# A change to a kernel

A Trainium2 kernel in Tile. Each change is traced through the code before it is run; then its result is given, and at the end why.

## The reference

~~~python
import numpy as np
import jax
import jax.numpy as jnp
def _softmax(x, axis=-1):
    return jax.nn.softmax(x, axis=axis)
def _gelu(x):
    return jax.nn.gelu(x, approximate=True)
def _silu(x):
    return jax.nn.silu(x)
def _sigmoid(x):
    return jax.nn.sigmoid(x)
def _layernorm(x, axis=-1, eps=1e-05):
    m = jnp.mean(x, axis=axis, keepdims=True)
    v = jnp.var(x, axis=axis, keepdims=True)
    return (x - m) / jnp.sqrt(v + eps)
def _scatter_add(tgt, idx, src, axis=0):
    return tgt.at[idx].add(src)
def _segment_sum(src, seg, n):
    return jax.ops.segment_sum(src, seg, n)
kernel_name = 'mk_seq_preln_d1_jaxref_r2_91e817'
def setup_inputs(seed: int=0):
    np.random.seed(seed)
    _w = jnp.asarray
    def _L0_attn_setup():
        import jax, jax.numpy as jnp
        import numpy as np
        import math
        PHI = (1 + math.sqrt(5)) / 2
        TABLE_SIZE = 2048
        TWO_PI = 2.0 * math.pi
        _ang = np.arange(TABLE_SIZE, dtype=np.float32) * (TWO_PI / TABLE_SIZE)
        SIN_T = jnp.asarray(np.sin(_ang))
        COS_T = jnp.asarray(np.cos(_ang))
        def lookup_sin_cos(theta):
            pos = theta / TWO_PI % 1.0 * TABLE_SIZE
            i0f = jnp.floor(pos)
            frac = pos - i0f
            i0 = i0f.astype(jnp.int32) % TABLE_SIZE
            i1 = (i0 + 1) % TABLE_SIZE
            s = SIN_T[i0] * (1.0 - frac) + SIN_T[i1] * frac
            c = COS_T[i0] * (1.0 - frac) + COS_T[i1] * frac
            return (s, c)
        key = jax.random.key(seed)
        ks = jax.random.split(key, 8)
        B, S, D, H = (2, 1024, 512, 16)
        dh = D // H
        return {'x': jax.random.normal(ks[0], (B, S, D), dtype=jnp.float32), 'w_q': jax.random.normal(ks[1], (H, dh), dtype=jnp.float32) * 0.02, 'b_q': jnp.zeros((H, dh), jnp.float32), 'phi_q': jnp.full((H, dh), PHI, jnp.float32), 'w_k': jax.random.normal(ks[2], (H, dh), dtype=jnp.float32) * 0.02, 'b_k': jnp.zeros((H, dh), jnp.float32), 'phi_k': jnp.full((H, dh), PHI, jnp.float32), 'w_v': jax.random.normal(ks[3], (H, dh), dtype=jnp.float32) * 0.02, 'b_v': jnp.zeros((H, dh), jnp.float32), 'w_out': jax.random.normal(ks[4], (D,), dtype=jnp.float32) * 0.02, 'b_out': jnp.zeros((D,), jnp.float32)}
    _L0_attn_in = _L0_attn_setup()
    def _L0_ffn_setup():
        import jax, jax.numpy as jnp
        import numpy as np
        E = 8
        K = 2
        CAPACITY_FACTOR = 1.25
        key = jax.random.key(seed)
        ks = jax.random.split(key, 4)
        B, T, C, H = (8, 1024, 512, 2048)
        x = jax.random.normal(ks[0], (B, T, C), jnp.float32)
        Wr = jax.random.normal(ks[1], (C, E), jnp.float32) * 0.02
        br = jnp.zeros((E,), jnp.float32)
        W1 = jax.random.normal(ks[2], (E, C, H), jnp.float32) * 0.02
        b1 = jnp.zeros((E, H), jnp.float32)
        W2 = jax.random.normal(ks[3], (E, H, C), jnp.float32) * 0.02
        b2 = jnp.zeros((E, C), jnp.float32)
        return {'x': x, 'Wr': Wr, 'br': br, 'W1': W1, 'b1': b1, 'W2': W2, 'b2': b2}
    _L0_ffn_in = _L0_ffn_setup()
    _d = {'L0_attn_x': _L0_attn_in['x'], 'L0_attn_w_q': _L0_attn_in['w_q'], 'L0_attn_b_q': _L0_attn_in['b_q'], 'L0_attn_phi_q': _L0_attn_in['phi_q'], 'L0_attn_w_k': _L0_attn_in['w_k'], 'L0_attn_b_k': _L0_attn_in['b_k'], 'L0_attn_phi_k': _L0_attn_in['phi_k'], 'L0_attn_w_v': _L0_attn_in['w_v'], 'L0_attn_b_v': _L0_attn_in['b_v'], 'L0_attn_w_out': _L0_attn_in['w_out'], 'L0_attn_b_out': _L0_attn_in['b_out'], 'L0_ffn_Wr': _L0_ffn_in['Wr'], 'L0_ffn_br': _L0_ffn_in['br'], 'L0_ffn_W1': _L0_ffn_in['W1'], 'L0_ffn_b1': _L0_ffn_in['b1'], 'L0_ffn_W2': _L0_ffn_in['W2'], 'L0_ffn_b2': _L0_ffn_in['b2']}
    _x0 = _d['L0_attn_x']
    _d['L0_attn_x'] = jax.random.normal(jax.random.fold_in(jax.random.key(seed), 1), (8, 1024, 512), dtype=_x0.dtype)
    del _x0
    return _d
def reference(L0_attn_x, L0_attn_w_q, L0_attn_b_q, L0_attn_phi_q, L0_attn_w_k, L0_attn_b_k, L0_attn_phi_k, L0_attn_w_v, L0_attn_b_v, L0_attn_w_out, L0_attn_b_out, L0_ffn_Wr, L0_ffn_br, L0_ffn_W1, L0_ffn_b1, L0_ffn_W2, L0_ffn_b2):
    def _L0_attn_ref(x, w_q, b_q, phi_q, w_k, b_k, phi_k, w_v, b_v, w_out, b_out):
        import jax, jax.numpy as jnp
        import numpy as np
        import math
        PHI = (1 + math.sqrt(5)) / 2
        TABLE_SIZE = 2048
        TWO_PI = 2.0 * math.pi
        _ang = np.arange(TABLE_SIZE, dtype=np.float32) * (TWO_PI / TABLE_SIZE)
        SIN_T = jnp.asarray(np.sin(_ang))
        COS_T = jnp.asarray(np.cos(_ang))
        def lookup_sin_cos(theta):
            pos = theta / TWO_PI % 1.0 * TABLE_SIZE
            i0f = jnp.floor(pos)
            frac = pos - i0f
            i0 = i0f.astype(jnp.int32) % TABLE_SIZE
            i1 = (i0 + 1) % TABLE_SIZE
            s = SIN_T[i0] * (1.0 - frac) + SIN_T[i1] * frac
            c = COS_T[i0] * (1.0 - frac) + COS_T[i1] * frac
            return (s, c)
        B, S, D = x.shape
        H, dh = w_q.shape
        scale = math.sqrt(2 * dh)
        t = jnp.arange(S, dtype=x.dtype).reshape(1, S, 1, 1)
        xh = x.reshape(B, S, H, dh)
        theta_q = xh / (1.0 + jnp.abs(w_q)) + b_q + t * phi_q
        sin_q, cos_q = lookup_sin_cos(theta_q)
        Q = jnp.concatenate([cos_q, sin_q], axis=-1)
        theta_k = xh / (1.0 + jnp.abs(w_k)) + b_k + t * phi_k
        sin_k, cos_k = lookup_sin_cos(theta_k)
        K = jnp.concatenate([cos_k, sin_k], axis=-1)
        theta_v = xh / (1.0 + jnp.abs(w_v)) + b_v
        sin_v, cos_v = lookup_sin_cos(theta_v)
        V = cos_v + sin_v
        scores = jnp.einsum('bqhd,bkhd->bhqk', Q, K) / scale
        causal = jnp.triu(jnp.ones((S, S), dtype=bool), k=1)
        scores = jnp.where(causal, -jnp.inf, scores)
        attn = jax.nn.softmax(scores, axis=-1)
        out = jnp.einsum('bhqk,bkhd->bqhd', attn, V).reshape(B, S, D)
        theta_out = out / (1.0 + jnp.abs(w_out)) + b_out
        sin_o, cos_o = lookup_sin_cos(theta_out)
        return cos_o + sin_o
    def _L0_ffn_ref(x, Wr, br, W1, b1, W2, b2):
        import jax, jax.numpy as jnp
        import numpy as np
        E = 8
        K = 2
        CAPACITY_FACTOR = 1.25
        B, T, C = x.shape
        cap = max(1, int(T / E * CAPACITY_FACTOR))
        probs = jax.nn.softmax(x @ Wr + br, axis=-1)
        topk_p, topk_e = jax.lax.top_k(probs, K)
        e_flat = topk_e.reshape(B, T * K)
        p_flat = topk_p.reshape(B, T * K)
        oh = jax.nn.one_hot(e_flat, E, dtype=jnp.int32)
        pos_all = jnp.cumsum(oh, axis=1) - oh
        pos = jnp.take_along_axis(pos_all, e_flat[:, :, None], axis=2)[:, :, 0]
        keep = pos < cap
        b_idx = jnp.arange(B)[:, None]
        flat_idx = (e_flat * B + b_idx) * cap + jnp.minimum(pos, cap - 1)
        x_rep = jnp.broadcast_to(x[:, :, None, :], (B, T, K, C)).reshape(B, T * K, C)
        buf = jnp.zeros((E * B * cap, C), x.dtype).at[flat_idx.reshape(-1)].add((x_rep * keep[:, :, None].astype(x.dtype)).reshape(-1, C))
        buf = buf.reshape(E, B * cap, C)
        h = jax.nn.relu(jnp.einsum('enc,ech->enh', buf, W1) + b1[:, None, :])
        y = jnp.einsum('enh,ehc->enc', h, W2) + b2[:, None, :]
        y_tok = y.reshape(E * B * cap, C)[flat_idx.reshape(-1)].reshape(B, T * K, C)
        y_tok = y_tok * (p_flat * keep.astype(x.dtype))[:, :, None]
        return y_tok.reshape(B, T, K, C).sum(axis=2)
    x = L0_attn_x
    x = x + _L0_attn_ref(_layernorm(x, axis=-1), L0_attn_w_q, L0_attn_b_q, L0_attn_phi_q, L0_attn_w_k, L0_attn_b_k, L0_attn_phi_k, L0_attn_w_v, L0_attn_b_v, L0_attn_w_out, L0_attn_b_out)
    x = x + _L0_ffn_ref(_layernorm(x, axis=-1), L0_ffn_Wr, L0_ffn_br, L0_ffn_W1, L0_ffn_b1, L0_ffn_W2, L0_ffn_b2)
    return x
~~~

## The kernel

This version passes the check below. Parts that the changes do not touch are left out, as marked.

~~~python
import math
from contextlib import ExitStack
import numpy as np
import concourse.bass as bass
import concourse.tile as tile
from concourse import mybir
from concourse.masks import make_identity
from concourse._compat import with_exitstack
F32 = mybir.dt.float32
I32 = mybir.dt.int32
BF16 = mybir.dt.bfloat16
AF = mybir.ActivationFunctionType
ALU = mybir.AluOpType
AX = mybir.AxisListType
PSUM = bass.MemoryType.PSUM
DRAM = bass.MemoryType.DRAM
P = 128
B, S, D = 8, 1024, 512
H, DH = 16, 32
NT = B * S
NTT = S // P
NCH = D // P
HPC = P // DH
E, HID, TOPK = 8, 2048, 2
CAP = int(S / E * 1.25)
SLOTS = B * CAP
JR = SLOTS // P
NSLOT = E * SLOTS
NHC = HID // P
EPS = 1e-5
TABLE = 2048
STEP = 2.0 * math.pi / TABLE
PER_RAD = TABLE / (2.0 * math.pi)
FINE = 2.0**16
FRACTION = 0xFFFF
TURN_SHIFT = 5
STEP_ACT = float(np.nextafter(np.float32(math.pi / 2.0**31), np.float32(0)))
COS_HALF = math.cos(STEP / 2)
LIFT = 2.0 / (2.0 * math.tan(STEP / 2)) ** 2
UNIT = COS_HALF / LIFT
SUM_SHIFT = TABLE / 8
# ... lines 42 to 47 stand in the diff
    ctx: ExitStack,
    tc: tile.TileContext,
    x,
    w_q,
    b_q,
    phi_q,
    w_k,
    b_k,
    phi_k,
    w_v,
    b_v,
    w_out,
    b_out,
    Wr,
    br,
    W1,
    b1,
    W2,
    b2,
    out,
):
    nc = tc.nc
    const = ctx.enter_context(tc.tile_pool(name="const", bufs=1))
    dram = ctx.enter_context(tc.tile_pool(name="dram", bufs=1, space=DRAM))
# ... lines 72 to 77 stand in the diff
    nc.vector.memset(quarter_c, math.pi / 2)
    split_c = const.tile([P, 1], F32, name="split_c")
# ... lines 80 to 87 stand in the diff
    nc.gpsimd.affine_select(
        out=before,
        in_=ones,
        compare_op=ALU.is_gt,
        fill=0.0,
        base=0,
        pattern=[[1, P]],
        channel_multiplier=-1,
    )
    future = const.tile([P, P], BF16, name="future")
    nc.vector.memset(future, 0.0)
    nc.gpsimd.affine_select(
        out=future,
        in_=future,
        compare_op=ALU.is_ge,
        fill=FUTURE,
        base=0,
# ... lines 105 to 115 stand in the diff
        allow_small_or_imprecise_dtypes=True,
    )
    e_row_low = const.tile([P, E], F32, name="e_row_low")
    nc.vector.tensor_scalar(e_row_low, e_row, float(E), None, ALU.subtract)
    dropped = const.tile([P, NTT, TOPK], F32, name="dropped")
    nc.gpsimd.iota(
# ... lines 122 to 129 stand in the diff
    vecs = const.tile([P, 6 * NCH], F32, name="vecs")
    inv_qk = const.tile([P, 2 * NCH], F32, name="inv_qk")
    def magnitude(t):
        nc.vector.scalar_tensor_tensor(t, t, -1.0, t, ALU.mult, ALU.max)
        nc.vector.tensor_scalar(t, t, 1.0, None, ALU.add)
        nc.vector.reciprocal(t, t)
    def wrap(t, spare):
        nc.vector.tensor_scalar(spare, t, ROUNDT, ROUNDT, ALU.add, ALU.subtract)
        nc.vector.tensor_tensor(t, t, spare, ALU.subtract)
    inv_v = const.tile([P, D], F32, name="inv_v")
    nc.sync.dma_start(inv_v, w_v.rearrange("h d -> (h d)").partition_broadcast(P))
    bias_v = const.tile([P, D], F32, name="bias_v")
    nc.sync.dma_start(bias_v, b_v.rearrange("h d -> (h d)").partition_broadcast(P))
    bias_o = const.tile([P, D], F32, name="bias_o")
    nc.sync.dma_start(bias_o, b_out.partition_broadcast(P))
    inv_o = const.tile([P, H // 2], F32, name="inv_o")
# ... lines 146 to 152 left out
    with tc.tile_pool(name="setup", bufs=1) as setup, tc.tile_pool(
        name="setup_ps", bufs=1, space=PSUM
    ) as setup_ps:
        vec_in = setup.tile([6 * NCH, P], F32, name="vec_in")
        for i, v in enumerate((w_q, w_k, b_q, b_k, phi_q, phi_k)):
            nc.sync.dma_start(
                vec_in[i * NCH : (i + 1) * NCH, :], v.rearrange("(c h) d -> c (h d)", h=HPC)
            )
        b1_in = setup.tile([E * NHC, P], F32, name="b1_in")
        nc.sync.dma_start(b1_in, b1.rearrange("e (c p) -> (e c) p", p=P))
        ps = setup_ps.tile([P, 6 * NCH], F32, name="ps_vec")
        nc.tensor.transpose(ps, vec_in, ident[: 6 * NCH, : 6 * NCH])
        nc.vector.tensor_copy(vecs, ps)
        ps = setup_ps.tile([P, P], F32, name="ps_b1")
        nc.tensor.transpose(ps, b1_in, ident)
        nc.vector.tensor_copy(b1_t, ps)
        wqk = vecs[:, : 2 * NCH]
        nc.vector.tensor_copy(inv_qk, wqk)
        magnitude(inv_qk)
        nc.vector.tensor_scalar(inv_qk, inv_qk, UNITS, None, ALU.mult)
        spare = setup.tile([P, D], F32, name="spare")
        magnitude(inv_v)
        nc.vector.tensor_scalar(inv_v, inv_v, UNITS, None, ALU.mult)
        for t in (bias_v, bias_o):
            nc.vector.tensor_scalar(t, t, UNITS, SUM_SHIFT * FINE, ALU.mult, ALU.add)
            wrap(t, spare)
        zero = setup.tile([P, D], F32, name="zero")
# ... lines 180 to 182 left out
        empty = setup.tile([P, E, JR, 2], I32, name="empty")
        nc.vector.memset(empty, 0)
        nc.gpsimd.iota(
            empty[:, :, :, 0], pattern=[[0, E], [0, JR]], base=NT, channel_multiplier=1
        )
        nc.sync.dma_start(
            slot_d[:NSLOT, :].rearrange("(e p j) c -> p e (j c)", e=E, p=P),
            empty.rearrange("p e j c -> p e (j c)"),
        )
    with ExitStack() as actx:
        actx.enter_context(
# ... lines 194 to 200 stand in the diff
        qkp = pool("qkp", 3)
        vp = pool("vp", 1)
        ep = pool("ep", 1)
        avp = pool("avp", 2)
        small = pool("small", 2)
        row2 = pool("row2", 2)
        ps_sc = pool("ps_sc", 2, space=PSUM)
        ps_av = pool("ps_av", 2, space=PSUM)
        ps_tr = pool("ps_tr", 2, space=PSUM)
        v_tiles = []
        for i in range(2):
            vt = vp.tile([P, NTT, HPC, 2 * DH], F32, name=f"v_{i}", tag=f"v_{i}")
            nc.vector.memset(vt[:, :, :, DH:], 0.0)
# ... lines 214 to 233 stand in the diff
                nc.sync.dma_start(
                    xt[:, 4 * h : 4 * h + 4, :], token_tiles(x[b])[:, 4 * h : 4 * h + 4, :]
                )
            st = small.tile([P, NTT, NCH, nc.vector.BN_STATS_DIM], F32, name="st_mid")
            mid_tiles[b] = (xt, st)
        def layernorm1(b, h):
            xt = xn_tiles[b][h]
            mv = small.tile([P, 4, nc.vector.BN_AGGR_DIM], F32, name="mv1")
            for t in range(4):
                st = small.tile([P, nc.vector.BN_STATS_DIM], F32, name="st")
# ... lines 244 to 249 stand in the diff
                    ALU.subtract, ALU.mult,
                )
        def split(p, r):
            nc.vector.tensor_scalar(r, p, TURN_SHIFT, None, ALU.logical_shift_left)
            nc.vector.tensor_scalar(p, p, FRACTION, None, ALU.bitwise_and)
        def square(f):
            nc.scalar.activation(f.bitcast(F32), f, AF.Square, bias=split_c, scale=1.0 / FINE)
        def sine(r):
            nc.scalar.activation(r.bitcast(F32), r, AF.Sin, scale=STEP_ACT)
        def times(out, f, s):
            nc.vector.scalar_tensor_tensor(out, f.bitcast(F32), LIFT, s, ALU.add, ALU.mult)
        bases = {}
        def load_base(n):
            b, c = divmod(n, NCH)
# ... lines 264 to 273 stand in the diff
            else:
                nc.sync.dma_start(p, base_d[c])
            bases[n] = p
        def qk_pre(n):
            b, c = divmod(n, NCH)
            base = bases.pop(n)
            p = qkt.tile([P, 2, S], I32, name="qk_f")
            r = qkt.tile([P, 2, S], I32, name="qk_r")
            for h in range(2):
                ps = ps_tr.tile([P, 4, P], F32, name="ps_t")
                for t in range(4):
                    nc.tensor.transpose(
                        ps[:, t, :], xn_tiles[b][h][:, t, c * P : (c + 1) * P], ident
                    )
                for i in range(2):
                    cols = (slice(None), i, slice(512 * h, 512 * (h + 1)))
                    nc.vector.scalar_tensor_tensor(
                        p[cols], ps.rearrange("p t q -> p (t q)"),
                        inv_qk[:, i * NCH + c : i * NCH + c + 1], base[cols], ALU.mult, ALU.add,
                    )
            split(p, r)
# ... lines 295 to 304 stand in the diff
            sine(r)
        def qk_post(st):
            c, f, s = st[0], st[1], st[2].bitcast(F32)
            times(c, f, c)
            times(s, f, s)
            pairs = []
            for pr in range(2):
                t = qkp.tile([P, 2, S], F32, name="qk")
                for a in range(2):
                    src = slice((2 * pr + a) * DH, (2 * pr + a + 1) * DH)
                    nc.sync.dma_start(t[a * 64 : a * 64 + DH, :, :], c[src, :, :])
                    nc.sync.dma_start(t[a * 64 + DH : a * 64 + 2 * DH, :, :], s[src, :, :])
                pairs.append(t)
            return pairs
        def by_token(t):
            return t.rearrange("p (t f) -> p t f", f=P)
        def along(row, c, n=NTT):
            return row[:, c * P : (c + 1) * P].unsqueeze(1).to_broadcast([P, n, P])
        def v_pre(n):
            b, c = divmod(n, NCH)
            t = trig.tile([P, S], F32, name="v_p", bufs=1)
            p = t.bitcast(I32)
            r = trig.tile([P, S], I32, name="t_r")
            for h in range(2):
                nc.vector.tensor_tensor(
                    by_token(t)[:, 4 * h : 4 * h + 4, :],
                    xn_tiles[b][h][:, :, c * P : (c + 1) * P], along(inv_v, c, 4), ALU.mult,
                )
            nc.vector.tensor_tensor(by_token(p), by_token(t), along(bias_v, c), ALU.add)
            split(p, r)
            return p, r
# ... lines 336 to 339 left out
        def o_pre(n, pos):
            c = n % NCH
            p = pos.bitcast(I32)
            r = trig.tile([P, S], I32, name="t_r")
            nc.vector.tensor_tensor(by_token(p), by_token(pos), along(bias_o, c), ALU.add)
            split(p, r)
            return p, r
        def o_post(n, st):
            f, s = st[0], st[1].bitcast(F32)
            b, ch = divmod(n, NCH)
            times(s, f, s)
            xt, stats = mid_tiles[b]
            xs = xt[:, :, ch * P : (ch + 1) * P]
            nc.vector.scalar_tensor_tensor(xs, by_token(s), SUM_UNIT, xs, ALU.mult, ALU.add)
            for t in range(NTT):
                nc.vector.bn_stats(stats[:, t, ch, :], xt[:, t, ch * P : (ch + 1) * P])
# ... lines 356 to 359 left out
        def scores(pair, h):
            es = []
            for kb, (q0, w) in enumerate(blocks(h)):
                ps = ps_sc.tile([P, 2, 512], F32, name="ps_s")
                own = kb >= 4 * h
                for a in range(2):
                    r = slice(a * 64, (a + 1) * 64)
                    nc.tensor.matmul(
                        ps[:, a, :w], lhsT=pair[r, 1, kb * P : (kb + 1) * P],
                        rhs=pair[r, 0, q0 : q0 + w], start=True, stop=not own,
                    )
                if own:
                    for a in range(2):
                        nc.tensor.matmul(
                            ps[:, a, :P], lhsT=ident_b, rhs=future, start=False, stop=True
                        )
                e = ep.tile([P, 2, w], F32, name=f"e_{w}", bufs=6 if w == 512 else 2)
                nc.scalar.activation(
                    e, ps[:, :, :w], AF.Exp, scale=UNIT * UNIT / math.sqrt(2 * DH)
                )
                es.append(e)
                yield es
        def attend(n, pr, h, es):
            vt = v_tiles[n % 2]
            av = ps_av.tile([P, 512], F32, name="av")
            for kb, (q0, w) in enumerate(blocks(h)):
                if kb:
                    yield
                for a in range(2):
                    nc.tensor.matmul(
                        av[a * 64 : (a + 1) * 64, q0 - 512 * h :], lhsT=vt[:, kb, 2 * pr + a, :],
                        rhs=es[kb][:, a, :], start=(kb == 0), stop=(kb == 4 * h + 3),
                    )
            av_sb = avp.tile([P, 512], F32, name="av_sb")
# ... lines 394 to 400 stand in the diff
                    try:
                        got = next(gens[i])
# ... lines 403 to 410 stand in the diff
                nc.tensor.transpose(ps[:, t, :], av_sb[:, t * P : (t + 1) * P], ident)
            av = ps.rearrange("p t (a f) -> p t a f", a=2)
            rec = small.tile([P, 4, 2, 1], F32, name="rec")
            nc.vector.reciprocal(rec, av[:, :, :, DH : DH + 1])
            dst = p.rearrange("p (t a d) -> p t a d", a=HPC, d=DH)
            nc.vector.tensor_tensor(
                dst[:, 4 * h : 4 * h + 4, 2 * pr : 2 * pr + 2, :], av[:, :, :, :DH],
                rec.to_broadcast([P, 4, 2, DH]), ALU.mult,
            )
        scatters = []
        def scatter_some(k):
            for _ in range(min(k, len(scatters))):
                idx, src = scatters.pop(0)
                nc.gpsimd.indirect_dma_start(
                    out=slot_d, out_offset=bass.IndirectOffsetOnAxis(ap=idx, axis=0),
                    in_=src, in_offset=None,
                )
        def router(b):
            xt, stats = mid_tiles[b]
            nc.sync.dma_start(token_tiles(out[b * S : (b + 1) * S, :]), xt)
            mv = small.tile([P, NTT, nc.vector.BN_AGGR_DIM], F32, name="mv")
            for t in range(NTT):
                nc.vector.bn_aggr(mv[:, t, :], stats[:, t, :, :].rearrange("p c s -> p (c s)"))
            rstd = inverse_root(mv[:, :, 1], "rstd")
# ... lines 435 to 466 stand in the diff
            def t2(name):
                return small.tile([P, NTT], F32, name=name)
            def each(t):
                return t.unsqueeze(2).to_broadcast([P, NTT, E])
            def every(t):
                return t.unsqueeze(1).to_broadcast([P, NTT, E])
# ... lines 473 to 478 stand in the diff
            TT(prob, prob, each(top), ALU.mult)
            gate = small.tile([P, NTT, TOPK], F32, name="gate")
            exp_id = small.tile([P, NTT, TOPK], F32, name="exp_id")
            hot = []
            for k in range(TOPK):
                nc.vector.tensor_reduce(gate[:, :, k], prob, AX.X, ALU.max)
                TT(tmp, prob, each(gate[:, :, k]), ALU.is_equal)
                STT(tmp, tmp, -float(E), every(e_row), ALU.mult, ALU.add)
                nc.vector.tensor_reduce(exp_id[:, :, k], tmp, AX.X, ALU.min)
                oh = t3(f"hot_{k}")
                TT(oh, every(e_row_low), each(exp_id[:, :, k]), ALU.is_equal)
                if k + 1 < TOPK:
                    STT(prob, oh, -2.0, prob, ALU.mult, ALU.add)
                hot.append(oh)
            mask, prior = t3("mask"), t3("prior")
            TT(mask, hot[0], hot[1], ALU.add)
# ... lines 495 to 502 stand in the diff
            nc.tensor.matmul(flat(place), lhsT=ones, rhs=flat(prior), start=False, stop=True)
            spot = small.tile([P, NTT, TOPK], F32, name="spot")
            for k in range(TOPK):
                TT(tmp, hot[k], place, ALU.mult)
                nc.vector.tensor_reduce(spot[:, :, k], tmp, AX.X, ALU.add)
            keep = small.tile([P, NTT, TOPK], F32, name="keep")
            nc.vector.tensor_scalar(keep, spot, float(CAP), None, ALU.is_lt)
            STT(spot, exp_id, float(SLOTS), spot, ALU.mult, ALU.add)
            STT(spot, spot, float(E * SLOTS + b * CAP), dropped, ALU.add, ALU.subtract)
            TT(spot, spot, keep, ALU.mult)
            TT(spot, spot, dropped, ALU.add)
            slot = small.tile([P, NTT, TOPK], I32, name="slot")
            nc.vector.tensor_copy(slot, spot)
            meta = small.tile([P, NTT, TOPK, 2], I32, name="meta")
            nc.gpsimd.iota(
                meta[:, :, :, 0], pattern=[[P, NTT], [0, TOPK]], base=b * S, channel_multiplier=1
            )
            nc.vector.tensor_copy(meta[:, :, :, 1].bitcast(F32), gate)
            for t in range(NTT):
                for k in range(TOPK):
# ... lines 523 to 611 stand in the diff
        hp = pool("hp", 24)
        xep = pool("xep", 2)
        gp = pool("gp", 4)
        yp = pool("yp", 3)
        bp = pool("bp", 2)
        mp = pool("mp", 1)
        ps_h = pool("ps_h", 3, space=PSUM)
        ps_y = pool("ps_y", 3, space=PSUM)
        ps_x = pool("ps_x", 2, space=PSUM)
        meta = mp.tile([P, E, JR, 2], I32, name="slots")
        nc.sync.dma_start(
            meta.rearrange("p e j c -> p e (j c)"),
            slot_d[:NSLOT, :].rearrange("(e p j) c -> p e (j c)", e=E, p=P),
        )
        NQ = 4
        HQ = HID // NQ
        weights = {}
        def load_weights(e):
            w1s, w2s = [], []
            b2_b = bp.tile([P, D], F32, name="b2_b")
            nc.sync.dma_start(b2_b, b2[e].partition_broadcast(P))
            for q in range(NQ):
                t = wp.tile([P, NCH, HQ], F32, name="w1")
# ... lines 635 to 637 left out
                w1s.append(t)
            for q in range(NQ):
                t = wp.tile([P, HQ // P, D], F32, name="w2")
# ... lines 641 to 643 left out
                w2s.append(t)
            weights[e] = (w1s, w2s, b2_b)
        chunks = []
        for e in range(E):
            for j0 in range(0, JR, 4):
                chunks.append((e, j0, min(4, JR - j0)))
        def gather(e, j0, nj):
            rows_ = []
            for j in range(j0, j0 + nj):
                xg = gp.tile([P, D], F32, name="xg")
# ... lines 654 to 657 left out
                rows_.append(xg)
            return rows_
        def turn(rows_):
            xe = xep.tile([P, NCH, 4 * P], F32, name="xe")
            for jl, xg in enumerate(rows_):
                ps = ps_x.tile([P, NCH, P], F32, name="ps_g")
                for c in range(NCH):
                    nc.tensor.transpose(ps[:, c, :], xg[:, c * P : (c + 1) * P], ident)
                nc.vector.tensor_copy(xe[:, :, jl * P : (jl + 1) * P], ps)
# ... lines 667 to 669 left out
        for i, (e, j0, nj) in enumerate(chunks):
# ... lines 671 to 675 left out
            if j0 == 0 and e + 1 < E:
                load_weights(e + 1)
            hs = []
            for hc in range(NHC):
                ps = ps_h.tile([P, 4 * P], F32, name="ps_hid")
                for c in range(NCH):
                    nc.tensor.matmul(
                        ps[:, :nn],
                        lhsT=w1s[hc // NQ][:, c, (hc % NQ) * P : (hc % NQ + 1) * P],
                        rhs=xe[:, c, :nn], start=(c == 0), stop=(c == NCH - 1),
                    )
                ht = hp.tile([P, 4 * P], F32, name="hid")
                nc.scalar.activation(
                    ht[:, :nn], ps[:, :nn], AF.Relu, bias=b1_t[:, e * NHC + hc : e * NHC + hc + 1]
                )
                hs.append(ht)
            for jl in range(nj):
                ps = ps_y.tile([P, D], F32, name="ps_out")
                for hc in range(NHC):
                    nc.tensor.matmul(
                        ps, lhsT=hs[hc][:, jl * P : (jl + 1) * P], rhs=w2s[hc // NQ][:, hc % NQ, :],
                        start=(hc == 0), stop=(hc == NHC - 1),
                    )
                yt = yp.tile([P, D], F32, name="y")
                nc.vector.tensor_tensor(yt, ps, b2_b, ALU.add)
                nc.vector.tensor_scalar(
                    yt, yt, meta[:, e, j0 + jl, 1:2].bitcast(F32), None, ALU.mult
                )
                nc.gpsimd.indirect_dma_start(
                    out=out,
                    out_offset=bass.IndirectOffsetOnAxis(ap=meta[:, e, j0 + jl, 0:1], axis=0),
                    in_=yt, in_offset=None, compute_op=ALU.add,
# ... lines 708 to 713 left out
def kernel(**inputs):
# ... lines 715 to 717 left out
    from concourse import mybir as _mybir
    from concourse.bass_utils import run_bass_kernel_spmd as _run
    nc = _bacc.Bacc("TRN2", target_bir_lowering=False, num_devices=1)
    arrays, args = {}, []
    for name in _INS:
        a = _np.ascontiguousarray(inputs[name])
        arrays[f"in_{name}_dram"] = a
        args.append(
            nc.dram_tensor(
                f"in_{name}_dram", a.shape, _mybir.dt.from_np(a.dtype), kind="ExternalInput"
            ).ap()
        )
    args.append(nc.dram_tensor("out_0_dram", (NT + P, D), F32, kind="ExternalOutput").ap())
# ... lines 731 to 733 left out
    return r.results[0]["out_0_dram"][:NT].reshape(B, S, D)
~~~

## The check

Each version is built for the chip and then run in the instruction-level simulator with its race detector on. The run must end, and the outputs must be finite and agree with the reference within bounds. A version can fail by a data race, a semaphore race, a deadlock, NaN or inf, wrong values, a read of memory that it has not written, or a refusal by the build. The simulator fills memory that was never written with NaN and refuses most reads of bytes that still belong to an earlier tile. Tile gives a tile its slot at its first write; tiles of one tag take their slots in the order in which the code first writes them, while other ready work may be reordered; a deadlock over slots is found when the kernel is built. The race detector takes semaphore waits and drains, with what follows from them, as order. Queue order serves between TensorE's matmuls and transposes, except in the row-tile case below; on another engine it does not order a compute instruction's write after an earlier compute instruction's read, whatever the distance. It also counts as data races, when nothing orders them, two engines on one PSUM bank and 32-partition quadrant, reads included; two matmuls from different row tiles of one tiling mode into one bank and quadrant; and two Pool instructions in which different Q7 cores both read or both write the same 16 partitions, the cores being counted from each operand's start partition. A wait on an engine's compute instruction covers its earlier compute instructions. Most reads of SBUF or PSUM bytes last written under another tensor's name are refused, padding included.

## Change 1, to the kernel above

~~~diff
--- before.py
+++ after.py
@@ -42,6 +42,7 @@
 SUM_UNIT = math.sqrt(2.0) * UNIT
 UNITS = PER_RAD * FINE
 ROUNDT = 1.5 * 2.0**23 * TABLE * FINE
+ROOT_GUESS = float(0x5F3759DF)
 FUTURE = -1.0e15
 @with_exitstack
 def preln_attn_moe_kernel(
@@ -72,6 +73,19 @@
     xn2_d = dram.tile([NT + P, D], F32, name="xn2_d")
     slot_d = dram.tile([NSLOT + S * TOPK, 2], I32, name="slot_d")
     base_d = dram.tile([NCH, P, 2, S], F32, name="base_d")
+    xctx = ExitStack()
+    xnp = xctx.enter_context(tc.tile_pool(name="xnp", bufs=4))
+    xn_tiles = {}
+    def token_tiles(dram_rows):
+        return dram_rows.rearrange("(t p) d -> p t d", p=P)
+    def load_x(b):
+        halves = []
+        for h in range(2):
+            xt = xnp.tile([P, 4, D], F32, name="xn")
+            nc.sync.dma_start(xt, token_tiles(x[b])[:, 4 * h : 4 * h + 4, :])
+            halves.append(xt)
+        xn_tiles[b] = halves
+    load_x(0)
     ident = const.tile([P, P], F32, name="ident")
     make_identity(nc, ident)
     quarter_c = const.tile([P, 1], F32, name="quarter_c")
@@ -80,8 +94,6 @@
     nc.vector.memset(split_c, -0.5)
     ident_b = const.tile([P, P], BF16, name="ident_b")
     nc.vector.tensor_copy(ident_b, ident)
-    neg_half = const.tile([P, NTT], F32, name="neg_half")
-    nc.vector.memset(neg_half, -0.5)
     ones = const.tile([P, P], F32, name="ones")
     nc.vector.memset(ones, 1.0)
     before = const.tile([P, P], F32, name="before")
@@ -105,11 +117,6 @@
         pattern=[[1, P]],
         channel_multiplier=-1,
     )
-    time_row = const.tile([P, S], F32, name="time_row")
-    nc.gpsimd.iota(
-        time_row, pattern=[[1, S]], base=0, channel_multiplier=0,
-        allow_small_or_imprecise_dtypes=True,
-    )
     e_row = const.tile([P, E], F32, name="e_row")
     nc.gpsimd.iota(
         e_row, pattern=[[1, E]], base=0, channel_multiplier=0,
@@ -122,8 +129,13 @@
         dropped, pattern=[[P * TOPK, NTT], [1, TOPK]], base=NSLOT, channel_multiplier=TOPK,
         allow_small_or_imprecise_dtypes=True,
     )
-    wr_sb = const.tile([P, NCH, E], F32, name="wr_sb")
-    nc.sync.dma_start(wr_sb, Wr.rearrange("(c p) e -> p c e", p=P))
+    wr_sb = const.tile([P, NCH, 32], F32, name="wr_sb")
+    nc.vector.memset(wr_sb, 0.0)
+    nc.sync.dma_start(wr_sb[:, :, :E], Wr.rearrange("(c p) e -> p c e", p=P))
+    gather_e = const.tile([P, E], F32, name="gather_e")
+    nc.vector.tensor_reduce(
+        gather_e, ident.rearrange("p (c k) -> p k c", k=32)[:, :E, :], AX.X, ALU.add
+    )
     br_b = const.tile([P, E], F32, name="br_b")
     nc.sync.dma_start(br_b, br.partition_broadcast(P))
     b1_t = const.tile([P, E * NHC], F32, name="b1_t")
@@ -194,7 +206,6 @@
             tc.manual_schedule(engines={mybir.EngineType.Activation, mybir.EngineType.PE})
         )
         pool = lambda name, bufs, **kw: actx.enter_context(tc.tile_pool(name=name, bufs=bufs, **kw))
-        xnp = pool("xnp", 4)
         xmp = pool("xmp", 1)
         qkt = pool("qkt", 1)
         trig = pool("trig", 2)
@@ -214,20 +225,21 @@
             nc.vector.memset(vt[:, :, :, DH : DH + 1], 1.0 / (SUM_UNIT * UNITS))
             v_tiles.append(vt)
         def inverse_root(var, name):
-            rstd = small.tile([P, var.shape[1]], F32, name=name)
-            nc.vector.tensor_scalar(rstd, var, EPS, None, ALU.add)
-            nc.gpsimd.tensor_tensor(rstd, rstd, neg_half[:, : var.shape[1]], ALU.pow)
-            return rstd
-        xn_tiles, mid_tiles = {}, {}
-        def token_tiles(dram_rows):
-            return dram_rows.rearrange("(t p) d -> p t d", p=P)
-        def load_x(b):
-            halves = []
-            for h in range(2):
-                xt = xnp.tile([P, 4, D], F32, name="xn")
-                nc.sync.dma_start(xt, token_tiles(x[b])[:, 4 * h : 4 * h + 4, :])
-                halves.append(xt)
-            xn_tiles[b] = halves
+            n = var.shape[1]
+            v = small.tile([P, n], F32, name=f"{name}_v")
+            y = small.tile([P, n], F32, name=name)
+            t = small.tile([P, n], F32, name=f"{name}_t")
+            nc.vector.tensor_scalar(v, var, EPS, None, ALU.add)
+            nc.vector.tensor_scalar(
+                y.bitcast(I32), v.bitcast(I32), -0.5, ROOT_GUESS, ALU.mult, ALU.add
+            )
+            nc.vector.tensor_scalar(v, v, -0.5, None, ALU.mult)
+            for _ in range(4):
+                nc.vector.tensor_tensor(t, y, y, ALU.mult)
+                nc.vector.tensor_tensor(t, t, v, ALU.mult)
+                nc.vector.scalar_tensor_tensor(y, t, 1.5, y, ALU.add, ALU.mult)
+            return y
+        mid_tiles = {}
         def load_mid(b):
             xt = xmp.tile([P, NTT, D], F32, name="x_mid")
             for h in range(2):
@@ -244,6 +256,17 @@
                 nc.vector.bn_stats(st, xt[:, t, :])
                 nc.vector.bn_aggr(mv[:, t, :], st)
             rstd = inverse_root(mv[:, :, 1], "rstd1")
+            if b == 0:
+                off = small.tile([P, 4], F32, name="off1", bufs=1)
+                nc.vector.scalar_tensor_tensor(
+                    off, mv[:, :, 0], -1.0, rstd, ALU.mult, ALU.mult
+                )
+                for t in range(4):
+                    nc.scalar.activation(
+                        xt[:, t, :], xt[:, t, :], AF.Identity, bias=off[:, t : t + 1],
+                        scale=rstd[:, t : t + 1],
+                    )
+                return
             for t in range(4):
                 nc.vector.tensor_scalar(
                     xt[:, t, :], xt[:, t, :], mv[:, t, 0:1], rstd[:, t : t + 1],
@@ -264,10 +287,14 @@
             p = qkt.tile([P, 2, S], F32, name="qk_base")
             if b == 0:
                 r = qkt.tile([P, 2, S], F32, name="qk_c")
+                nc.gpsimd.iota(
+                    p, pattern=[[0, 2], [1, S]], base=0, channel_multiplier=0,
+                    allow_small_or_imprecise_dtypes=True,
+                )
                 for i in range(2):
                     phi = vecs[:, (4 + i) * NCH + c : (4 + i) * NCH + c + 1]
                     bias = vecs[:, (2 + i) * NCH + c : (2 + i) * NCH + c + 1]
-                    nc.vector.tensor_scalar(p[:, i, :], time_row, phi, bias, ALU.mult, ALU.add)
+                    nc.vector.tensor_scalar(p[:, i, :], p[:, i, :], phi, bias, ALU.mult, ALU.add)
                 nc.vector.tensor_scalar(p, p, UNITS, None, ALU.mult)
                 wrap(p, r)
                 nc.sync.dma_start(base_d[c], p)
@@ -295,10 +322,13 @@
             return p, r
         def qk_abs(st):
             f, r = st
-            square(f)
             c = qkt.tile([P, 2, S], F32, name="qk_c")
-            nc.scalar.activation(c, r, AF.Abs)
-            return c, f, r
+            for i in range(2):
+                nc.scalar.activation(c[:, i, :], r[:, i, :], AF.Abs)
+                yield c, f, r
+            for i in range(2):
+                square(f[:, i, :])
+                yield c, f, r
         def qk_sin(st):
             c, f, r = st
             nc.scalar.activation(c, c, AF.Sin, bias=quarter_c, scale=-STEP_ACT)
@@ -394,7 +424,7 @@
             q = 2 * (n % NCH) + pr
             nc.vector.tensor_scalar(av_sb, av, inv_o[:, q : q + 1], None, ALU.mult)
             yield av_sb
-        def run(*gens, aside=iter(())):
+        def run(*gens, aside=()):
             last, live = [None] * len(gens), list(range(len(gens)))
             while live:
                 for i in list(live):
@@ -403,8 +433,14 @@
                         last[i] = got if got is not None else last[i]
                     except StopIteration:
                         live.remove(i)
-                next(aside, None)
+                for g in aside:
+                    next(g, None)
             return last
+        def rest(gen):
+            got = None
+            for got in gen:
+                pass
+            return got
         def turn(pr, h, av_sb, p):
             ps = ps_tr.tile([P, 4, P], F32, name="ps_t")
             for t in range(4):
@@ -435,32 +471,60 @@
             prob = small.tile([P, NTT, E], F32, name="prob")
             TT = nc.vector.tensor_tensor
             STT = nc.vector.scalar_tensor_tensor
-            def logits(t, xT):
-                lg = ps_tr.tile([P, E], F32, name="ps_t")
-                for c in range(NCH):
-                    nc.tensor.matmul(
-                        lg, lhsT=xT[:, c, :], rhs=wr_sb[:, c, :],
-                        start=(c == 0), stop=(c == NCH - 1),
-                    )
-                TT(prob[:, t, :], lg, br_b, ALU.add)
-            before_ = None
-            for t in range(NTT):
+            def rows(t):
                 xn = row2.tile([P, D], F32, name="xn2")
                 nc.vector.tensor_scalar(
                     xn, xt[:, t, :], mv[:, t, 0:1], rstd[:, t : t + 1], ALU.subtract, ALU.mult
                 )
                 r0 = b * S + t * P
                 nc.sync.dma_start(xn2_d[r0 : r0 + P, :], xn)
+                return xn
+            def features(xn, xT, i):
                 ps = ps_tr.tile([P, NCH, P], F32, name="ps_t")
                 for c in range(NCH):
                     nc.tensor.transpose(ps[:, c, :], xn[:, c * P : (c + 1) * P], ident)
-                xT = row2.tile([P, NCH, P], F32, name="xT")
-                nc.scalar.copy(xT, ps)
-                if before_ is not None:
-                    logits(*before_)
-                before_ = (t, xT)
+                nc.vector.tensor_copy(xT[:, :, i * P : (i + 1) * P], ps)
+            def parts(xT):
+                ps = ps_tr.tile([P, 2 * P], F32, name="ps_t")
+                for c in range(NCH):
+                    nc.tensor.matmul(
+                        ps[32 * c : 32 * (c + 1), :], lhsT=wr_sb[:, c, :], rhs=xT[:, c, :],
+                        start=True, stop=True, tile_position=(0, 32 * c),
+                    )
+                lg = row2.tile([P, 2 * P], F32, name="lg", bufs=1)
+                nc.vector.tensor_copy(lg, ps)
+                return lg
+            def whole(g, lg):
+                ps = ps_tr.tile([P, 2, E], F32, name="ps_t")
+                for i in range(2):
+                    nc.tensor.matmul(
+                        ps[:, i, :], lhsT=lg[:, i * P : (i + 1) * P], rhs=gather_e,
+                        start=True, stop=True,
+                    )
+                TT(
+                    prob[:, 2 * g : 2 * g + 2, :], ps,
+                    br_b.unsqueeze(1).to_broadcast([P, 2, E]), ALU.add,
+                )
+            ahead = rows(0)
+            yield
+            lg, xT_ = None, None
+            for g in range(NTT // 2):
+                if g:
+                    lg = parts(xT_)
+                xT_ = row2.tile([P, NCH, 2 * P], F32, name="xT", bufs=1)
+                for i in range(2):
+                    xn = ahead
+                    if 2 * g + i + 1 < NTT:
+                        ahead = rows(2 * g + i + 1)
+                    features(xn, xT_, i)
+                    if i == 0:
+                        yield
+                if g:
+                    whole(g - 1, lg)
                 yield
-            logits(*before_)
+            lg = parts(xT_)
+            yield
+            whole(NTT // 2 - 1, lg)
             yield
             def t3(name):
                 return small.tile([P, NTT, E], F32, name=name)
@@ -473,6 +537,7 @@
             top, tmp = t2("top"), t3("tmp")
             nc.vector.tensor_reduce(top, prob, AX.X, ALU.max)
             TT(prob, prob, each(top), ALU.subtract)
+            yield
             nc.scalar.activation(prob, prob, AF.Exp)
             nc.vector.tensor_reduce(top, prob, AX.X, ALU.add)
             nc.vector.reciprocal(top, top)
@@ -495,8 +560,7 @@
             nc.vector.memset(prior[:, 0, :], 0.0)
             for t in range(1, NTT):
                 TT(prior[:, t, :], prior[:, t - 1, :], mask[:, t - 1, :], ALU.add)
-            for _ in range(6):
-                yield
+            yield
             place = ps_tr.tile([P, NTT, E], F32, name="ps_t")
             flat = lambda t: t.rearrange("p t e -> p (t e)")
             nc.tensor.matmul(flat(place), lhsT=before, rhs=flat(mask), start=True, stop=False)
@@ -523,89 +587,103 @@
                     scatters.append((slot[:, t, k : k + 1], meta[:, t, k, :]))
             yield
         NCK = B * NCH
-        load_x(0)
+        load_base(0)
         for h in range(2):
             layernorm1(0, h)
-        load_base(0)
-        load_mid(0)
-        qk_st, v_st = qk_pre(0), v_pre(0)
-        qk_st = qk_abs(qk_st)
+        qk_st = rest(qk_abs(qk_pre(0)))
         qk_sin(qk_st)
+        pairs = qk_post(qk_st)
+        v_st = v_pre(0)
         sine(v_st[1])
         square(v_st[0])
-        pairs = qk_post(qk_st)
         v_post(0, v_st)
         load_base(1)
-        qk_st, v_st = qk_pre(1), v_pre(1)
-        load_base(2)
+        load_mid(0)
         last = None
         route = iter(())
+        def keep(box, gen):
+            for box[0] in gen:
+                yield
+        def after(wait, gen):
+            yield from wait
+            yield from gen
         for n in range(NCK + 1):
             live, more, late = n < NCK, n + 1 < NCK, last is not None
             b, c = divmod(n, NCH)
-            scatter_some(4)
             if live:
                 pos_n = trig.tile([P, S], F32, name="o_p")
                 (e00,) = run(scores(pairs[0], 0))
+            if n == 0:
+                qk_st, v_st = qk_pre(1), v_pre(1)
+                load_base(2)
             if late:
                 e11, av10, pos = last
                 turn(1, 0, av10, pos)
+            if more:
+                places = [None]
+                asides = [keep(places, qk_abs(qk_st)), route]
+            else:
+                asides = [route]
             if live:
                 av11, e01 = run(
                     attend(n - 1, 1, 1, e11) if late else iter(()), scores(pairs[0], 1),
-                    aside=route,
-                )
-                for _ in route:
-                    pass
-                if c == 1 and b > 0:
-                    load_mid(b)
+                    aside=asides,
+                )
             else:
                 (av11,) = run(attend(n - 1, 1, 1, e11))
             if more:
-                qk_st = qk_abs(qk_st)
+                rest(asides[0])
+                qk_st = places[0]
                 square(v_st[0])
+            if c == 1 and b > 0:
+                load_mid(b)
             if live:
                 (av00,) = run(attend(n, 0, 0, e00))
             if late:
                 turn(1, 1, av11, pos)
                 o_st = o_pre(n - 1, pos)
-            scatter_some(4)
             if more:
                 qk_sin(qk_st)
                 sine(v_st[1])
             if late:
-                square(o_st[0])
                 sine(o_st[1])
             if more:
                 next_pairs = qk_post(qk_st)
                 v_post(n + 1, v_st)
-            if late:
-                o_post(n - 1, o_st)
             if live:
                 (av01,) = run(attend(n, 0, 1, e01))
                 turn(0, 0, av00, pos_n)
+                (e10,) = run(scores(pairs[1], 0))
+            if late:
+                square(o_st[0])
+                o_post(n - 1, o_st)
             if late and c == 0:
                 route = router(b - 1)
             if not live:
-                run(route)
+                rest(route)
                 break
-            scatter_some(4)
-            (e10,) = run(scores(pairs[1], 0))
             if n + 2 < NCK:
                 qk_st = qk_pre(n + 2)
                 v_st = v_pre(n + 2)
             if n + 3 < NCK:
                 load_base(n + 3)
             turn(0, 1, av01, pos_n)
-            e11, av10 = run(scores(pairs[1], 1), attend(n, 1, 0, e10), aside=route)
-            if c in (0, 1) and b + 1 < B:
-                if c == 0:
-                    load_x(b + 1)
-                layernorm1(b + 1, c)
-            scatter_some(4)
+            wait = iter(range(5)) if late and c == 0 else iter(())
+            e11, av10 = run(
+                scores(pairs[1], 1), attend(n, 1, 0, e10), aside=[after(wait, route)]
+            )
+            if c == 1:
+                rest(route)
+            scatter_some(len(scatters))
+            if c == 0 and b + 1 < B:
+                load_x(b + 1)
+            if c == 1 and b + 1 < B:
+                for h in range(2):
+                    layernorm1(b + 1, h)
             last = (e11, av10, pos_n)
             pairs = next_pairs if more else None
         scatter_some(len(scatters))
+    xctx.close()
     with ExitStack() as fctx:
         pool = lambda name, bufs, **kw: fctx.enter_context(tc.tile_pool(name=name, bufs=bufs, **kw))
         wp = pool("wp", 6)
~~~

### Trace

1. The hunks, in order.
 - `ROOT_GUESS` is a new constant.
 - `xnp`, `token_tiles`, `load_x` and `load_x(0)` move ahead of setup, under `xctx`.
 - `neg_half` and `time_row` go.
 - `wr_sb` becomes [P, 4, 32], and `gather_e` [P, 8] is new.
 - `inverse_root` becomes a DVE Newton loop with tags `{name}_v` and `{name}_t`.
 - `layernorm1` uses ACT for b == 0, with tag `off1`.
 - `load_base` has its iota write `p` directly.
 - `qk_abs` becomes a generator working in halves.
 - `run` takes several asides; `rest`, `keep` and `after` are new.
 - `router` is split into `rows`, `features`, `parts` and `whole`, with `ps_tr`, `xT` and `lg`.
 - The main loop is reordered, and `xctx.close()` follows it.

2. Pools and constants. `xctx` opens after `const` and `dram`, and closes after `actx`, so nesting is last-in first-out. `wr_sb` is memset whole and then its first 8 columns are loaded, so columns 8..31 hold zeros. `gather_e[p,k]` sums `ident[p, 32c+k]` over c, which is 1 where p % 32 == k < 8. That adds the four quadrant partials. `time_row` frees 4096 bytes per partition, while `lg` takes 1024 and `wr_sb` grows by 384. The one `xT` buffer of 4096 bytes equals the two old buffers of 2048.

3. Does `inverse_root` survive integer arithmetic in fp32? The bits of v near 1.0 are about 1.065e9, and the Trainium skill's VectorE page says integer operands are converted and exact only below 2^24. The seed is therefore rounded by about 64 to 128 units, roughly 1e-5 relative. Four Newton steps, y = (1.5 - 0.5·v·y·y)·y, remove that. `v` is read for the seed before it is scaled in place, and Tile orders the pair.

4. `layernorm1(0, h)` forms `off = -mean·rstd`, then Identity(rstd·x + off), which is the same normalisation. The [P,1] scale and bias operands are legal on ACT. In `load_base` the iota writes both rows of `p` under that name before `tensor_scalar` reads them.

5. Can a slot of one tag block the fixed PE/ACT order?
 - `e_512` has 6 buffers: e00 takes 1 and e11 holds 5. In the joint run, `attend(n-1,1,1)` issues its kb 0 matmuls before `scores` needs a slot for its kb 0, so one frees each trip. e10 comes after `attend(n,0,0)` and `attend(n,0,1)`.
 - `o_p` has 2 buffers: `pos_n` is first written by `turn(0,0,...)` while pos of n-1 awaits `o_post`. That is two live tiles.
 - `t_r` has 2: v's is finished at `v_post`, and o's at `o_post` before `v_pre(n+2)`.
 - `qk_c` has 1: `load_base(2)` at n=0 precedes `qk_abs(1)`, and `load_base(3)` follows `qk_post(1)`.
 No cycle appears.

6. `parts` on PE: four matmuls with K=128, M=32, `tile_position=(0, 32c)`, output partitions 32c..32c+31. They share one row tile and use four different quadrants of one bank. Each has `start=True`, and the Trainium skill's PSUM page says that clears bits only in the quadrants written, so they do not disturb each other. The DVE copy reads after all four.

7. Is `qk_abs` fully issued before `qk_sin`? `keep` runs `for box[0] in gen: yield`. The first joint run lasts 9 trips (8 yields of `scores`, then the stop), and `rest(asides[0])` drains the remainder. `places[0]` ends as (c, f, r).

8. Does every step of `router(b-1)` get issued? At n=4, c=0 and late, so `route = router(0)`, followed by `wait = iter(range(5))` and `aside=[after(wait, route)]`. `run(scores(pairs[1],1), attend(n,1,0,e10))` makes 9 trips: 8 yields and one stop for `scores`; `attend` stops at trip 5. Each trip calls `next` on the aside once. Calls 1 to 5 yield from `wait`, and calls 6 to 9 take four steps of `route`: `rows(0)`; the first half of g=0; the second half of g=0; and for g=1 `parts`, a new `xT_`, and its first half.

9. What becomes of `route` when `run` returns? The list with the `after` object is a temporary that only `run` holds. When `run` returns, the object is freed while suspended inside `yield from gen`. In CPython, freeing a suspended generator closes it, and closing one suspended in `yield from` calls `close()` on the inner generator. The inner one is `route` itself. So `router(0)` ends at its fourth yield out of fourteen, though the caller still holds its name.

10. At n=5 the first run's `asides` hold `route`, whose `next(g, None)` now gives None, and `if c == 1: rest(route)` loops zero times. Therefore `whole`, the softmax, top-k, `place`, `slot`, `meta` and the appends to `scatters` are never issued for batch 0. A middle trip, n=16, repeats this with `router(3)`. At n=32 `not live` runs `rest(route)` directly, with no `after` in between, so `router(7)` runs whole. Batches 0 to 6 lose their routing. The earlier empty `route = iter(())` is a tuple iterator without `close`, so n=0..3 are harmless.

11. Does the loss show first as something other than values? `slot_d[:NSLOT]` was filled from `empty`: index NT + p, gate 0. Unrouted slots keep that, so gathers do not reach the unwritten `xn2_d` rows of batches 0..6. The fill of rows from NT on is in left-out lines. `lg` and the half-written `xT_` of a closed router are never read. The first statement of `router` already sent `xt` to `out`, so those batches are finite.

12. Size of the error: for batches 0..6 the output is x after attention with no expert term. h has an rms near 0.3, y about 0.02·sqrt(2048)·0.3 ≈ 0.27, and gates near 0.2, so the missing term is about 0.1 per kept token beside outputs of order 1. It is absent in seven eighths of the tensor.

13. Weighing: the slot order, column tiles and Newton root close. The premature close of `route` happens in Python while instructions are issued, on every schedule, and leaves a consistent instruction stream without the routing of seven batches. The expected failure is finite, wrong output; the only softening would be very loose bounds.

Verdict before the run: it gives wrong values (chance of passing: 5 in 100).

### Result

The version gave wrong values.

~~~text
output 0 (8, 1024, 512): relative error 3.586e-02 (under 2e-2 is asked for); farthest at (2, 558, 278): 1.1543442010879517 for 1.645661473274231
~~~

## Trying a fix

Step 9 found it: `yield from gen` in `after` closes `route` once `run` returns. The 3.586e-02 against 2e-2 fits missing expert terms in batches 0 to 6, and the farthest element, (2, 558, 278), lies in batch 2. The wrapper must leave `route` suspended.

~~~diff
--- before.py
+++ after.py
@@ -607,5 +607,6 @@
         def after(wait, gen):
             yield from wait
-            yield from gen
+            for _ in gen:
+                yield
         for n in range(NCK + 1):
             live, more, late = n < NCK, n + 1 < NCK, last is not None
~~~

Closing a generator suspended in a plain `for` does not close an iterator that the caller still holds, so `route` resumes: four steps at n=4, nine at n=5, the last through `rest(route)`. The new risk is the interleaved routing of seven batches, so far never issued: slot order in `ps_tr`, races, or top-2 choices. Each `ps_t` is copied out before the second next one, and `router(7)` already ran whole, which favours a pass. Chance of passing: 87 in 100.

The patched version passed the check.

The pass agrees with batches 0 to 6 now being routed under the joint runs; the patched version was not run on a chip. The patch cures the fault and gives up no part of the change. The forecast's "the last through `rest(route)`" is false: nine calls in the first joint run of n=5 reach the thirteenth yield, the second joint run takes the fourteenth, and `rest(route)` finds nothing left. Its "so far never issued" overlooks the first four steps.

## Why change 1 failed

Python's rule decides: closing a generator suspended in `yield from` closes the inner one too, while a plain `for` leaves an iterator that others still hold open. Before the change `aside=route` was passed directly, with no wrapper to drop. A chip would get the same instruction stream without the routing, so it would be harmed too (not run).

The trace in hindsight. Steps 8 to 10 decided it, and the recount agrees: 9 calls, five for `wait`, the router left at its fourth of fourteen yields, `router(7)` spared by the direct `rest(route)`.

Step 11 is false in "The first statement of `router` already sent `xt` to `out`": that store is the second statement, after `xt, stats = mid_tiles[b]`. The conclusion stands.

Step 5 rests on left-out lines for the widths from `blocks` and for `v_post`; step 11 leaves open the left-out fill of rows from NT on.

The result settles that the missing term exceeds the bound. The patched version's pass, with those lines untouched, shows that the check accepts the Newton root, the column tiles and the slot order.

To carry over. When a kernel's issue order is driven by Python generators, and one that must be resumed later is wrapped in a temporary generator, check whether the wrapper uses `yield from`: if it is dropped while suspended there, it closes the inner generator and the remaining instructions are never issued.
